# A change to a kernel

A Trainium2 kernel in raw Bass. Each change is traced through the code before it is run; then its result is given, and at the end why.

## The inputs

From the reference program:

~~~python
kernel_name = 'mk_adj_ffn_d1_adj_r2_54eb05'
~~~

The reference program's inputs, by name, type and shape:

~~~text
x: float32 [1354, 256]
adj: float32 [1354, 1354]
L0_gnn_Wq: float32 [256, 2048]
L0_gnn_Wk: float32 [256, 2048]
L0_gnn_Wv: float32 [256, 2048]
L0_gnn_Wout: float32 [2048, 256]
L0_ffn_Wg: float32 [256, 8]
L0_ffn_bg: float32 [8]
L0_ffn_W1: float32 [8, 256, 1024]
L0_ffn_b1: float32 [8, 1024]
L0_ffn_W2: float32 [8, 1024, 256]
L0_ffn_b2: float32 [8, 256]
~~~

## The kernel

This version passes the check below. Parts that the changes do not touch are left out, as marked.

~~~python
from contextlib import ExitStack
import concourse.bass as bass
from concourse import mybir
ALU = mybir.AluOpType
ACT = mybir.ActivationFunctionType
AX = mybir.AxisListType
F32 = mybir.dt.float32
F16 = mybir.dt.float16
I32 = mybir.dt.int32
U32 = mybir.dt.uint32
P = 128
N = 1354
D = 256
H = 8
E = 8
FF = 1024
DT = D // P
FT = FF // P
T = (N + P - 1) // P
TAIL = N - (T - 1) * P
TP = T // 2
NP = T * P
BLOCKS = (2 * N + E * (P - 1)) // P
WIN = N // 8 + 2
PAD = 16
QW = PAD + NP
CH = [(0, 512), (512, 512), (1024, N - 1024)]
PG = [(0, 4), (4, 4), (8, T - 8)]
XR, YR = 4, 4
QUADS = (BLOCKS - 1) // 4
GROUPS = 15
EPS = 1e-5
S_X = 2.0 ** 8
S_W = 2.0 ** 9
S_Q = 2.0 ** 5
S_V = 2.0 ** 8
S_P = 2.0 ** 12
S_H = 2.0 ** 6
S_LOGIT = S_Q * S_Q * 16.0
HALF = 0.5
S_ACC = S_P * S_V
S_G = 2.0 ** 10
assert BLOCKS == 4 * QUADS + 1
MASKED = -1.0e6
class Map:
    def __init__(self, arena):
        self.arena, self.at = arena, 0
    def take(self, cols, dt):
        size = 4 if dt in (F32, I32, U32) else 2
        view = self.arena[:, self.at // 2:(self.at + cols * size) // 2]
        self.at += cols * size
        return view if dt == F16 else view.bitcast(dt)
def build(nc, x, adj, Wq, Wk, Wv, Wout, Wg, bg, W1, b1, W2, b2, out, w_split, yn_rows, mix):
    with ExitStack() as ctx:
        def sb(name, shape, dt):
            return ctx.enter_context(nc.sbuf_tensor(name, shape, dt))
        def sem(name):
            return ctx.enter_context(nc.semaphore(name))
        ARENA = 198528 // 2
        arena = sb("arena", [P, ARENA], F16)
        acc = sb("acc", [P, T, D], F32)
# ... lines 62 to 64 left out
        zero = sb("zero", [P, 1], F32)
        b1T = sb("b1T", [P, E * FT], F32)
# ... lines 67 to 72 left out
        act_dummy = sb("act_dummy", [P, 1], F32)
# ... lines 74 to 80 left out
        wqkv = [m.take(2 * DT * H * D, F16).rearrange("p (s f n) -> p s f n", s=2, f=DT) for _ in range(3)]
        wk_s, wq_s, wv_s = wqkv
        xnT = m.take(2 * DT * NP, F16).rearrange("p (s f n) -> p s f n", s=2, f=DT)
        vT = m.take(2 * DT * QW, F16).rearrange("p (s f n) -> p s f n", s=2, f=DT)
        kT = m.take(2 * DT * QW, F16).rearrange("p (s f n) -> p s f n", s=2, f=DT)
        at_q = m.at
        qT = m.take(2 * DT * QW, F16).rearrange("p (s f n) -> p s f n", s=2, f=DT)
# ... lines 88 to 102 left out
        ROOM = 9
        late = T - -(-ROOM * 1024 // N)
        w_room = bias[:, late:T, :].rearrange("p t n -> p (t n)")
        w_in = [w_room[:, 1024 * c:1024 * (c + 1)] for c in range(ROOM)] + [stage[:, c, :] for c in range(3)]
# ... lines 107 to 123 left out
        row_hot = ynsp.rearrange("p t s d -> p (t s d)")[:, 0:2 * T * P].rearrange("p (k t n) -> p k t n", k=2, t=T)
        block_hot = f.take(2 * T * BLOCKS, F16).rearrange("p (k t j) -> p k t j", k=2, t=T)
        block_id = f.take(2 * T * BLOCKS, F16).rearrange("p (k t j) -> p k t j", k=2, t=T)
        f.at = max(f.at, at_stage)
        wg_sb = f.take(DT * E, F32).rearrange("p (f e) -> p f e", f=DT)
        wg_s = f.take(2 * DT * E, F16).rearrange("p (s f e) -> p s f e", s=2, f=DT)
        bgbc = f.take(E, F32)
        rowok = f.take(T * E, F32).rearrange("p (t e) -> p t e", e=E)
        chosen = f.take((T + 1) * E, F16).rearrange("p (t e) -> p t e", e=E)
        tri = f.take(P, F16)
        ones = f.take(P, F16)
        onesr = f.take(E, F32)
        iota_i = f.take(P, I32)
        iota_f = f.take(P, F32)
        jb_i = f.take(BLOCKS + 1, I32)
        jb_f = f.take(BLOCKS + 1, F32)
        ids_i = f.take(T + 1, I32)
        ids = f.take(T + 1, F32)
        glog = f.take(T * E, F32).rearrange("p (t e) -> p t e", e=E)
        top8 = f.take(T * E, F32).rearrange("p (t e) -> p t e", e=E)
        idx8 = f.take(T * E, U32).rearrange("p (t e) -> p t e", e=E)
        idxf = f.take(T * E, F32).rearrange("p (t e) -> p t e", e=E)
        one = f.take(2 * T * E, F32).rearrange("p (k t e) -> p k t e", k=2, e=E)
        slot_e = f.take(T * E, F32).rearrange("p (t e) -> p t e", e=E)
        pick = f.take(2 * T * E, F32).rearrange("p (k t e) -> p k t e", k=2, e=E)
        slotf = f.take(2 * T, F32).rearrange("p (k t) -> p k t", k=2)
        sloti = f.take(2 * T, I32).rearrange("p (k t) -> p k t", k=2)
        rowi = f.take(2 * T, I32).rearrange("p (k t) -> p k t", k=2)
        rowf = f.take(2 * T, F32).rearrange("p (k t) -> p k t", k=2)
        blockf = f.take(2 * T, F32).rearrange("p (k t) -> p k t", k=2)
        gate = f.take(2 * T, F32).rearrange("p (k t) -> p k t", k=2)
        gate_s = f.take(2 * 2 * T, F16).rearrange("p (s k t) -> p s k t", s=2, k=2)
        gap = f.take(T, F32)
        expgap = f.take(T, F32)
        den = f.take(T, F32)
        countsi = f.take(E, I32)
        padi = f.take(E, I32)
        padf = f.take(E, F32)
        ends = f.take(E, F32)
        base = f.take(E, F32)
        block_gate = f.take(2 * 2 * T * BLOCKS, F16).rearrange("p (s k t j) -> p s k t j", s=2, k=2, t=T)
        spare = f.take(BLOCKS, F32)
        token = f.take(BLOCKS, U32)
# ... lines 167 to 172 left out
        ps = ctx.enter_context(nc.psum_tensor("ps", [P, 8, 512], F32))
        flat = ps[:, :, :].rearrange("p b n -> p (b n)")
        S_BANK = (6, 7, 5)
        T_BANK, O_BANK = 1, 0
        xt_bank = ps[:, 0, 0:D].bitcast(F16)
        ynT_ps = [ps[:, b, 0:D].bitcast(F16) for b in (4, 5, 1, 2)]
        H_BANK, Y_BANK = 1, 3
        glog_ps = ps[:, 6, 0:T * E].rearrange("p (t e) -> p t e", e=E)
        rank = ps[:, 7, 0:(T + 1) * E].rearrange("p (t e) -> p t e", e=E)
        token_ps, gate_ps = ps[:, 4, 0:BLOCKS], ps[:, 5, 0:BLOCKS]
        names = """consts_ready x_tail_zero x_loaded b1_loaded stats_done meanvar_done var_done std_done rstd_done
            xn_ready xT_done xT_hi xT_lo b1_done b1_ready w_hi w_lo
            masks_made masks_ready pads_ready prob_pad
            wo_free wo_loaded wo_hi wo_ready proj_done proj_hi proj_lo
            qk_done logits_done chunkmax_done rowmax_ready shift_ready exp_done t_done p_hi p_lo av_done recip_ready norm_ready acc_done
            stage_free piece_loaded0 piece_loaded1 piece_hi piece_scaled piece_split piece_stored
            stats2_done meanvar2_done var2_done std2_done rstd2_done yn_ready ynsp_hi ynsp_lo ynT_done ynT_ready
            gate_in wg_hi wg_lo gate_done glog_ready top8_ready idx_ready idxf_ready gap_ready expgap_ready den_ready gate1_ready
            gate2_ready gate_ready onehot_ready chosen_ready rank_done countsi_ready padi_ready padf_ready ends_ready
            base_e_ready slot_e_ready pick_ready slotf_ready sloti_ready rowi_ready rowf_ready blockf_ready
# ... lines 193 to 198 left out
        w_loaded = [sem(f"w_loaded{c}") for c in range(12)]
        expert_loaded = [sem(f"expert_loaded{e}") for e in range(E)]
        def head_start(h):
            return 169 * h + h // 4, PAD - (2 * h - 8 * (h // 4))
        assert N // 8 == 169 and N % 8 == 2
        PAIR = (4, 6, 2, 0) * 3 + (2, 0, 4)
        def pair(k):
            b = PAIR[k]
            return ps[:, b:b + 2, :].rearrange("p b (j n) -> p (b j) n", j=2)
        def group_io(k, part, c0):
            if k >= 12:
                a, n = PG[k - 12]
                return vo[:, part, a:a + n, :], pair(k)[:, 0:n, :], S_V / (S_Q * S_W)
            buf, q = (kT, qT, vT)[k // 4], k % 4
            rows = buf[:, part, q // 2, bass.ds(c0, 8 * WIN)].rearrange("p (t b) -> p b t", b=8)
            return rows[:, 4 * (q % 2):4 * (q % 2) + 4, :], pair(k)[:, :, 0:WIN], S_Q / (S_X * S_W)
        def col(buf, t):
            return buf[:, bass.ds(t, 1)]
        def sl(buf, t):
            return buf[:, bass.ds(t, 1), :].rearrange("p t n -> p (t n)")
        W1r = W1.rearrange("e k n -> (e k) n")
        W2r = W2.rearrange("e k n -> (e k) n")
        ADJ = [(0, 1), (1, late), (late, T - 1), (T - 1, T)]
        adj_in = [sem(f"adj_in{k}") for k in range(len(ADJ))]
        def experts_of(eng, i, n=5):
            word = eng.value_load(block_expert[0:1, bass.ds(i, 1)], min_val=0, max_val=E ** 6 - 1)
            return [eng.snap((word // E ** u) % E, min_val=0, max_val=E - 1) for u in range(n)]
        def token_rows(dram, view):
            left = N + P - NP
            return ((dram[0:NP, :].rearrange("(t p) d -> p t d", p=P), view), (dram[NP:N + P, :], view[0:left, 0, :]))
        block = ctx.enter_context(nc.Block())
        @block.sync
        def _(sp):
            sp.wait_ge(s["x_tail_zero"], 1)
            sp.dma_start(acc[:, 0:T - 1, :], x[0:(T - 1) * P, :].rearrange("(t p) d -> p t d", p=P)).then_inc(s["x_loaded"], 16)
            sp.dma_start(acc[0:TAIL, T - 1, :], x[(T - 1) * P:N, :]).then_inc(s["x_loaded"], 16)
            sp.dma_start(b1rows, b1.rearrange("e (f p) -> (e f) p", p=P)).then_inc(s["b1_loaded"], 16)
            for c in range(12):
                w, ft, half = (Wk, Wq, Wv)[c // 4], c // 2 % 2, c % 2
                sp.dma_start(w_in[c], w[ft * P:(ft + 1) * P, half * 1024:(half + 1) * 1024]).then_inc(w_loaded[c], 16)
            def wout(h):
                sp.wait_ge(s["wo_free"], h + 1)
                sp.dma_start(wo_in, Wout[bass.ds(h * D, D), :].rearrange("(f p) n -> p f n", p=P)).then_inc(s["wo_loaded"], 16)
            def expert_weights(e):
                for q in range(4):
                    sp.wait_ge(s["stage_free"], e * 4 + q + 1)
                    if q < 2:
                        src = W1r[bass.ds(e * D + q * P, P), :]
                        dst = stage[:, q % 2, :]
                    else:
                        src = W2r[bass.ds(e * FF + (q - 2) * 512, 512), :].rearrange("(f p) n -> p f n", p=P)
                        dst = stage[:, q % 2, :].rearrange("p (f n) -> p f n", n=D)
                    sp.dma_start(dst, src).then_inc(s[f"piece_loaded{q % 2}"], 16)
# ... lines 252 to 265 left out
            def expert_in(e):
                sp.dma_start(we[:, e, :].rearrange("p (k n) -> p k n", k=4), w_split[e * P:(e + 1) * P, :, :]).then_inc(expert_loaded[e], 16)
            def experts_in(es):
                for e in es:
                    sp.wait_ge(expert_loaded[e], 16)
                    sp.sem_inc(s["experts_ready"], 1)
# ... lines 272 to 277 left out
            sp.wait_ge(s["ynsp_lo"], T)
            for rows, view in token_rows(yn_rows, ynsp.rearrange("p t s d -> p t (s d)")):
                sp.dma_start(rows, view).then_inc(s["yn_stored"], 16)
            sp.wait_ge(s["acc_done"], T * H + 1)
            sp.dma_start(b2bc, b2.partition_broadcast(P)).then_inc(s["b2_loaded"], 16)
            expert_in(5)
            sp.wait_ge(s["base_ready"], 1)
            for rows, view in token_rows(mix, acc[:, :, :]):
                sp.dma_start(rows, view).then_inc(s["base_stored"], 16)
            sp.wait_ge(s["x_in"], 16 * XR)
            expert_in(6)
            expert_in(7)
            experts_in(range(4, E))
            sp.wait_ge(s["mixed"], 16 * BLOCKS)
            sp.dma_start(out[:, :], mix[0:N, :]).then_inc(s["out_stored"], 16)
            sp.wait_ge(s["out_stored"], 16)
        @block.gpsimd
        def _(pool):
            gp = nc.gpsimd
            gp.memset(ident[:], 0.0).then_inc(s["consts_ready"], 1)
            pool.wait_ge(s["consts_ready"], 1)
            gp.affine_select(out=ident[:], in_=ident[:], compare_op=ALU.not_equal, fill=1.0, base=0,
                             pattern=[[-1, P]], channel_multiplier=1).then_inc(s["consts_ready"], 1)
            pool.wait_ge(s["consts_ready"], 2)
            gp.tensor_scalar(ident16[:], ident[:], 1.0, None, ALU.mult).then_inc(s["consts_ready"], 1)
            gp.memset(wscale[:], S_W).then_inc(s["consts_ready"], 1)
            gp.memset(zero[:], 0.0).then_inc(s["consts_ready"], 1)
            gp.memset(prob[:, N:NP], 0.0).then_inc(s["prob_pad"], 1)
            pool.wait_ge(s["w_lo"], ROOM)
            gp.memset(bias[:, T - 1, :], 0.0).then_inc(s["masks_made"], 1)
            pool.wait_ge(s["w_lo"], 12)
            for k, (a, b) in enumerate(ADJ):
                pool.wait_ge(adj_in[k], 16)
                for t in range(a, b):
                    row = bias[:, t, :]
                    gp.tensor_scalar(masked, row, 0.0, HALF * MASKED, ALU.is_equal, ALU.mult).then_inc(s["masks_made"], 1)
                    pool.wait_ge(s["masks_made"], t + 2)
                    gp.tensor_tensor(row, row, masked, ALU.add).then_inc(s["masks_ready"], 1)
                    pool.wait_ge(s["masks_ready"], t + 1)
            pool.wait_ge(s["consts_ready"], 5)
            gp.memset(pool_credit[:], 0.0).then_inc(s["stage_free"], 2)
            with pool.Fori(0, E) as e:
                for q in range(4):
                    n = e * 4 + q
                    src = stage[:, q % 2, :]
                    pool.wait_ge(s[f"piece_loaded{q % 2}"], 32 * e + 16 * (q // 2) + 16)
                    gp.tensor_tensor(src, src, wscale[:].to_broadcast([P, 1024]), ALU.mult).then_inc(s["piece_scaled"], 1)
                    pool.wait_ge(s["piece_scaled"], n + 1)
                    gp.tensor_tensor(split_out[:, 0, :], src, zero[:].to_broadcast([P, 1024]), ALU.add).then_inc(s["piece_hi"], 1)
                    pool.wait_ge(s["piece_hi"], n + 1)
                    gp.tensor_tensor(split_out[:, 1, :], src, split_out[:, 0, :], ALU.subtract).then_inc(s["stage_free"], 1)
                    pool.wait_ge(s["stage_free"], n + 3)
                    a, c = 2 * (q // 2), (q % 2) * 1024
                    dst = w_split[bass.ds(e * P, P), a:a + 2, c:c + 1024]
                    gp.dma_start(dst, split_out).then_inc(s["piece_stored"], 16)
                    pool.wait_ge(s["piece_stored"], 16 * n + 16)
            pool.wait_ge(s["piece_stored"], 16 * 4 * E)
            gp.iota(iota_i, pattern=[[1, P]], base=0, channel_multiplier=0).then_inc(s["route_ints"], 1)
            gp.iota(jb_i, pattern=[[P, BLOCKS + 1]], base=0, channel_multiplier=0).then_inc(s["route_ints"], 1)
            gp.iota(ids_i[:, 0:T], pattern=[[P, T]], base=1, channel_multiplier=1).then_inc(s["route_ints"], 1)
            gp.iota(ids_i[:, T:T + 1], pattern=[[1, 1]], base=N + 1, channel_multiplier=1).then_inc(s["route_ints"], 1)
# ... lines 339 to 342 left out
            gp.memset(onesr, 1.0).then_inc(s["route_consts"], 1)
            pool.wait_ge(s["route_ints"], 7)
            gp.tensor_scalar(iota_f, iota_i, 1.0, None, ALU.mult).then_inc(s["route_consts"], 1)
            gp.tensor_scalar(jb_f, jb_i, 1.0, None, ALU.mult).then_inc(s["route_consts"], 1)
            gp.tensor_scalar(ids, ids_i, 1.0, None, ALU.mult).then_inc(s["route_consts"], 1)
            gp.affine_select(out=rowok, in_=rowok, compare_op=ALU.is_ge, fill=0.0, base=N - 1,
                             pattern=[[-P, T], [0, E]], channel_multiplier=-1).then_inc(s["route_consts"], 1)
            gp.affine_select(out=tri, in_=tri, compare_op=ALU.is_ge, fill=0.0, base=-1,
                             pattern=[[1, P]], channel_multiplier=-1).then_inc(s["route_consts"], 1)
            pool.wait_ge(s["route_consts"], 7)
            gp.tensor_tensor(ids[:, 0:T], ids[:, 0:T], rowok[:, :, 0], ALU.mult).then_inc(s["route_consts"], 1)
            def gather(j):
                gp.indirect_dma_start(xb[:, j % XR, :], None, yn_rows[:, :],
                                      bass.IndirectOffsetOnAxis(ap=token[:, j:j + 1], axis=0)).then_inc(s["x_in"], 16)
            pool.wait_ge(s["token_ready"], 1)
            pool.wait_ge(s["yn_stored"], 32)
            pool.wait_ge(s["gate_done"], 1)
            for j in range(XR):
                if j > 0:
                    pool.wait_ge(s["x_in"], 16 * j)
                gather(j)
            pool.wait_ge(s["base_stored"], 32)
            for j in range(BLOCKS):
                if j + XR < BLOCKS:
                    pool.wait_ge(s["ex_T"], j + 1)
                    pool.wait_ge(s["x_in"], 16 * (j + XR))
                    gather(j + XR)
                pool.wait_ge(s["ys_ready"], j + 1)
                if j > 0:
                    pool.wait_ge(s["mixed"], 16 * j)
                gp.indirect_dma_start(mix[:, :], bass.IndirectOffsetOnAxis(ap=token[:, j:j + 1], axis=0), yb[:, j % YR, :], None,
                                      compute_op=ALU.add).then_inc(s["mixed"], 16)
        @block.scalar
        def _(act):
            A = nc.scalar
            def copy(dst, src, scale):
                return A.activation(dst, src, ACT.Copy, scale=scale)
            act.wait_ge(s["var_done"], 1)
            A.activation(std[:], std[:], ACT.Sqrt).then_inc(s["std_done"], 1)
            for k in range(TP + 1):
                w = 2 * P if k < TP else P
                act.wait_ge(s["xT_done"], k + 1)
                copy(xnT[:, 0, :, 2 * P * k:2 * P * k + w], ps[:, k, 0:2 * w].rearrange("p (f n) -> p f n", f=DT), S_X
                     ).then_inc(s["xT_hi"], 1)
            act.wait_ge(s["consts_ready"], 5)
            A.activation(act_dummy[:], zero[:], ACT.Exp)
            def weights_hi(chunks):
                for c in chunks:
                    act.wait_ge(w_loaded[c], 16)
                    copy(wqkv[c // 4][:, 0, (c // 2) % 2, (c % 2) * 1024:(c % 2 + 1) * 1024], w_in[c], S_W).then_inc(s["w_hi"], 1)
            def probs(h, t):
                i = h * T + t
                act.wait_ge(s["shift_ready"], i + 1)
                A.activation(prob[:, 0:N], logits, ACT.Exp, bias=shift[:], scale=1.0 / HALF,
                             accum_out=col(sums, t)).then_inc(s["exp_done"], 1)
            def probs_hi(i):
                for g_, (c0, k) in enumerate(PG):
                    act.wait_ge(s["t_done"], 3 * i + g_ + 1)
                    copy(probT[:, 0, c0 * P:(c0 + k) * P], ps[:, T_BANK + g_, 0:k * P], S_P).then_inc(s["p_hi"], 1)
            def head(h, first=False, last=False):
                _, c0 = head_start(h)
                for k in range(GROUPS):
                    if k == 4 and first:
                        weights_hi(range(8, 12))
                    if k == 8:
                        act.wait_ge(s["wo_loaded"], 16 * h + 16)
                        copy(wo_s[:, 0, :, :], wo_in, S_W).then_inc(s["wo_hi"], 1)
                    if k == 12:
                        probs(h, 0)
                    act.wait_ge(s["proj_done"], GROUPS * h + k + 1)
                    dst, src, scale = group_io(k, 0, c0)
                    copy(dst, src, scale).then_inc(s["proj_hi"], 1)
                with act.Fori(0, T - 1) as t:
                    i = h * T + t
                    probs_hi(i)
                    probs(h, t + 1)
                if last:
                    act.wait_ge(s["var2_done"], 1)
                    A.activation(std[:, 0:T - 1], std[:, 0:T - 1], ACT.Sqrt).then_inc(s["std2_done"], 1)
                probs_hi(h * T + T - 1)
            weights_hi(range(8))
            head(0, first=True)
            with act.Fori(1, H - 1) as h:
                head(h)
            act.wait_ge(s["gate_in"], 32)
            copy(wg_s[:, 0, :, :], wg_sb, S_W).then_inc(s["wg_hi"], 1)
            head(H - 1, last=True)
            for t in range(T + 2):
                if t == 5:
                    act.wait_ge(s["var2_done"], 2)
                    A.activation(std[:, T - 1:T], std[:, T - 1:T], ACT.Sqrt).then_inc(s["std2_done"], 1)
                    A.activation(act_dummy[:], zero[:], ACT.Exp)
                if t < T:
                    act.wait_ge(s["yn_ready"], t + 1)
                    copy(ynsp[:, t, 0, :], yn[:, t, :], S_X).then_inc(s["ynsp_hi"], 1)
                if t >= 2:
                    act.wait_ge(s["ynT_done"], t - 1)
                    copy(ynT[:, t - 2, :, :, :].rearrange("p s f n -> p (s f n)"), ynT_ps[(t - 2) % 4], 1.0).then_inc(s["ynT_ready"], 1)
            act.wait_ge(s["gap_ready"], 1)
            A.activation(expgap, gap, ACT.Exp).then_inc(s["expgap_ready"], 1)
            A.activation(act_dummy[:], zero[:], ACT.Gelu)
            def gelu(j, e):
                for ft in range(FT):
                    if ft % 4 == 0:
                        act.wait_ge(s["ex_h"], 2 * j + ft // 4 + 1)
                        act.wait_ge(s["ex_h_lo"], 2 * j + ft // 4 + 1)
                    last = A.activation(hid[:, ft * P:(ft + 1) * P], flat[:, 512 * H_BANK + ft * P:512 * H_BANK + (ft + 1) * P],
                                        ACT.Gelu, bias=b1T[:, bass.ds(e * FT + ft, 1)], scale=1.0 / (S_X * S_W))
                    if ft % 4 == 3:
                        last.then_inc(s["gelu_done"], 1)
            act.wait_ge(s["block_expert_ready"], 1)
            gelu(0, experts_of(A, 0)[0])
            with act.Fori(0, QUADS) as i:
# ... lines 456 to 459 left out
        def _(dve):
            V = nc.vector
            def row_stats(tag, t):
                return V.bn_stats(stats[:, t, :], acc[:, t, :]).then_inc(s["stats%s_done" % tag], 1)
            def row_vars(tag, a, b, eps):
                dve.wait_ge(s["stats%s_done" % tag], b)
                for t in range(a, b):
                    V.bn_aggr(meanvar[:, t, :], stats[:, t, :]).then_inc(s["meanvar%s_done" % tag], 1)
                dve.wait_ge(s["meanvar%s_done" % tag], b)
                V.tensor_scalar(std[:, a:b], meanvar[:, a:b, 1], eps, None, ALU.add).then_inc(s["var%s_done" % tag], 1)
            def row_scales(tag, a, b, n):
                dve.wait_ge(s["std%s_done" % tag], n)
                V.reciprocal(rstd[:, a:b], std[:, a:b]).then_inc(s["rstd%s_done" % tag], 1)
                dve.wait_ge(s["rstd%s_done" % tag], n)
            def normalise(dst, t):
                return V.tensor_scalar(dst[:, t, :], acc[:, t, :], meanvar[:, t, 0:1], rstd[:, t:t + 1], ALU.subtract, ALU.mult)
            V.memset(acc[:, T - 1, :], 0.0).then_inc(s["x_tail_zero"], 1)
            dve.wait_ge(s["x_loaded"], 32)
            for t in range(T):
                row_stats("", t)
            row_vars("", 0, T, EPS)
            row_scales("", 0, T, 1)
            for t in range(T):
                normalise(xn, t).then_inc(s["xn_ready"], 1)
            for k in range(TP + 1):
                w = 2 * P if k < TP else P
                dve.wait_ge(s["xT_hi"], k + 1)
                V.scalar_tensor_tensor(xnT[:, 1, :, 2 * P * k:2 * P * k + w], ps[:, k, 0:2 * w].rearrange("p (f n) -> p f n", f=DT),
                                       S_X, xnT[:, 0, :, 2 * P * k:2 * P * k + w], ALU.mult, ALU.subtract).then_inc(s["xT_lo"], 1)
            dve.wait_ge(s["b1_done"], 1)
            V.tensor_copy(b1T[:], ps[:, 6, 0:E * FT]).then_inc(s["b1_ready"], 1)
            V.memset(qT[:, :, :, PAD + N - 8:QW], 0.0).then_inc(s["pads_ready"], 1)
            V.memset(vT[:, :, :, PAD + N - 8:QW], 0.0).then_inc(s["pads_ready"], 1)
            def weights_lo(chunks):
                for c in chunks:
                    w = wqkv[c // 4][:, :, (c // 2) % 2, (c % 2) * 1024:(c % 2 + 1) * 1024]
                    dve.wait_ge(s["w_hi"], c + 1)
                    V.scalar_tensor_tensor(w[:, 1, :], w_in[c], S_W, w[:, 0, :], ALU.mult, ALU.subtract).then_inc(s["w_lo"], 1)
            def row_logits(h, t, c):
                i = h * T + t
                c0, w = CH[c]
                dve.wait_ge(s["qk_done"], 3 * i + c + 1)
                if c == 0:
                    dve.wait_ge(s["masks_ready"], t + 1)
                V.scalar_tensor_tensor(logits[:, c0:c0 + w], ps[:, S_BANK[c], 0:w], HALF / S_LOGIT,
                                       bias[:, bass.ds(t, 1), c0:c0 + w].rearrange("p t n -> p (t n)"),
                                       ALU.mult, ALU.add).then_inc(s["logits_done"], 1)
            def row_max(h, t, c):
                c0, w = CH[c]
                dve.wait_ge(s["logits_done"], 3 * (h * T + t) + c + 1)
                V.tensor_reduce(chunkmax[:, c:c + 1], logits[:, c0:c0 + w], AX.X, ALU.max).then_inc(s["chunkmax_done"], 1)
            def row_shift(h, t):
                i = h * T + t
                dve.wait_ge(s["chunkmax_done"], 3 * i + 3)
                V.tensor_reduce(col(rowmax, t), chunkmax[:, 0:3], AX.X, ALU.max).then_inc(s["rowmax_ready"], 1)
                dve.wait_ge(s["rowmax_ready"], i + 1)
                V.tensor_scalar(shift[:], col(rowmax, t), -1.0 / HALF, None, ALU.mult).then_inc(s["shift_ready"], 1)
            def probs_lo(i, g_):
                c0, k = PG[g_]
                dve.wait_ge(s["p_hi"], 3 * i + g_ + 1)
                V.scalar_tensor_tensor(probT[:, 1, c0 * P:(c0 + k) * P], ps[:, T_BANK + g_, 0:k * P], S_P,
                                       probT[:, 0, c0 * P:(c0 + k) * P], ALU.mult, ALU.subtract).then_inc(s["p_lo"], 1)
            def gather_rows(h, t):
                i = h * T + t
                V.reciprocal(recip[:], col(sums, t)).then_inc(s["recip_ready"], 1)
                dve.wait_ge(s["recip_ready"], i + 1)
                V.scalar_tensor_tensor(norm[:], col(rowmax, t), 0.5 * HALF * MASKED, recip[:], ALU.is_gt, ALU.mult).then_inc(s["norm_ready"], 1)
                dve.wait_ge(s["norm_ready"], i + 1)
                dve.wait_ge(s["av_done"], i + 1)
                V.scalar_tensor_tensor(sl(acc, t), ps[:, O_BANK, 0:D], norm[:], sl(acc, t), ALU.mult, ALU.add).then_inc(s["acc_done"], 1)
            def expert_inputs(t):
                if t < T:
                    normalise(yn, t).then_inc(s["yn_ready"], 1)
                if t >= 1:
                    dve.wait_ge(s["ynsp_hi"], t)
                    V.scalar_tensor_tensor(ynsp[:, t - 1, 1, :], yn[:, t - 1, :], S_X, ynsp[:, t - 1, 0, :],
                                           ALU.mult, ALU.subtract).then_inc(s["ynsp_lo"], 1)
# ... lines 537 to 549 left out
            def head(h, first=False, last=False):
                _, c0 = head_start(h)
                for k in range(GROUPS):
                    if k == 4 and first:
                        weights_lo(range(8, 12))
                        dve.wait_ge(s["xn_ready"], T)
                        V.tensor_scalar(acc[:, :, :], acc[:, :, :], S_ACC, None, ALU.mult).then_inc(s["acc_done"], 1)
                    if k == 8:
                        dve.wait_ge(s["wo_hi"], h + 1)
                        V.scalar_tensor_tensor(wo_s[:, 1, :, :], wo_in, S_W, wo_s[:, 0, :, :], ALU.mult, ALU.subtract).then_inc(s["wo_free"], 1)
                    if k == 12:
                        for c in range(3):
                            row_logits(h, 0, c)
                            row_max(h, 0, c)
                        row_shift(h, 0)
                    dve.wait_ge(s["proj_hi"], GROUPS * h + k + 1)
                    hi, src, scale = group_io(k, 0, c0)
                    lo, _, _ = group_io(k, 1, c0)
                    V.scalar_tensor_tensor(lo, src, scale, hi, ALU.mult, ALU.subtract).then_inc(s["proj_lo"], 1)
                if last:
                    tile(h, 0)
                with dve.Fori(1 if last else 0, T - 1) as t:
                    tile(h, t)
                    if last:
                        V.bn_stats(sl(stats, t - 1), sl(acc, t - 1)).then_inc(s["stats2_done"], 1)
                if last:
                    dve.wait_ge(s["acc_done"], T * H)
                    row_stats("2", T - 2)
                    row_vars("2", 0, T - 1, EPS * S_ACC * S_ACC)
                    for g_ in range(3):
                        probs_lo(h * T + T - 1, g_)
                    row_scales("2", 0, T - 1, 1)
                    for t in range(5):
                        expert_inputs(t)
                    gather_rows(h, T - 1)
                    dve.wait_ge(s["acc_done"], T * H + 1)
                    row_stats("2", T - 1)
                    row_vars("2", T - 1, T, EPS * S_ACC * S_ACC)
                    for t in range(5, T - 1):
                        expert_inputs(t)
                    row_scales("2", T - 1, T, 2)
                    for t in range(T - 1, T + 1):
                        expert_inputs(t)
                else:
                    for g_ in range(3):
                        probs_lo(h * T + T - 1, g_)
                    gather_rows(h, T - 1)
            V.memset(dve_credit[:, 0:1], 0.0).then_inc(s["wo_free"], 1)
            weights_lo(range(8))
            head(0, first=True)
            with dve.Fori(1, H - 1) as h:
                head(h)
            dve.wait_ge(s["gate_in"], 32)
            dve.wait_ge(s["wg_hi"], 1)
            V.scalar_tensor_tensor(wg_s[:, 1, :, :], wg_sb, S_W, wg_s[:, 0, :, :], ALU.mult, ALU.subtract).then_inc(s["wg_lo"], 1)
            head(H - 1, last=True)
            dve.wait_ge(s["gate_done"], 1)
            V.scalar_tensor_tensor(glog, glog_ps, 1.0 / (S_X * S_W), bgbc.unsqueeze(1).to_broadcast([P, T, E]),
                                   ALU.mult, ALU.add).then_inc(s["glog_ready"], 1)
            dve.wait_ge(s["glog_ready"], 1)
# ... lines 610 to 615 left out
            dve.wait_ge(s["idx_ready"], T)
            V.tensor_copy(idxf, idx8).then_inc(s["idxf_ready"], 1)
            dve.wait_ge(s["route_consts"], 8)
            dve.wait_ge(s["idxf_ready"], 1)
            for k in range(2):
                V.tensor_tensor(one[:, k, :, :], iota_f[:, 0:E].unsqueeze(1).to_broadcast([P, T, E]),
                                idxf[:, :, k:k + 1].to_broadcast([P, T, E]), ALU.is_equal).then_inc(s["onehot_ready"], 1)
            dve.wait_ge(s["onehot_ready"], 2)
            V.tensor_tensor(chosen[:, 0:T, :], one[:, 0, :, :], one[:, 1, :, :], ALU.add).then_inc(s["chosen_ready"], 1)
# ... lines 625 to 650 left out
            dve.wait_ge(s["rowi_ready"], 1)
            V.tensor_copy(rowf, rowi).then_inc(s["rowf_ready"], 1)
            dve.wait_ge(s["rowf_ready"], 1)
            dve.wait_ge(s["yn_stored"], 32)
            V.tensor_tensor(blockf, slotf, rowf, ALU.subtract).then_inc(s["blockf_ready"], 1)
            dve.wait_ge(s["blockf_ready"], 1)
            for k in range(2):
                V.tensor_tensor(block_hot[:, k, :, :], jb_f[:, 0:BLOCKS].unsqueeze(1).to_broadcast([P, T, BLOCKS]),
                                blockf[:, k, :].unsqueeze(2).to_broadcast([P, T, BLOCKS]), ALU.is_equal).then_inc(s["block_hot_ready"], 1)
            for k in range(2):
                dve.wait_ge(s["block_hot_ready"], k + 1)
                V.tensor_tensor(block_id[:, k, :, :], block_hot[:, k, :, :],
                                ids[:, 0:T].unsqueeze(2).to_broadcast([P, T, BLOCKS]), ALU.mult).then_inc(s["block_id_ready"], 1)
                V.tensor_tensor(row_hot[:, k, :, :], iota_f.unsqueeze(1).to_broadcast([P, T, P]),
                                rowf[:, k, :].unsqueeze(2).to_broadcast([P, T, P]), ALU.is_equal).then_inc(s["row_hot_ready"], 1)
            V.tensor_tensor(jcmp[0:1, :, :], jb_f[0:1, :].unsqueeze(2).to_broadcast([1, BLOCKS + 1, E]),
                            ends[0:1, :].unsqueeze(1).to_broadcast([1, BLOCKS + 1, E]), ALU.is_ge).then_inc(s["jcmp_ready"], 1)
            dve.wait_ge(s["token_done"], 1)
            V.scalar_tensor_tensor(spare, token_ps, 0.0, ids[:, T:T + 1].to_broadcast([P, BLOCKS]), ALU.is_equal, ALU.mult
# ... lines 670 to 678 left out
            for u in range(4, -1, -1):
                dst = block_expert[0:1, :] if u == 0 else jword[0:1, :]
                V.scalar_tensor_tensor(dst, word, float(E), jexp[0:1, u:u + 4 * QUADS - 3:4], ALU.mult, ALU.add
                                       ).then_inc(s["block_expert_ready" if u == 0 else "jmin_ready"], 1)
                if u > 0:
                    dve.wait_ge(s["jmin_ready"], 6 - u)
# ... lines 685 to 692 left out
            for a in range(2):
                for k in range(2):
                    V.tensor_tensor(block_gate[:, a, k, :, :], block_hot[:, k, :, :],
                                    gate_s[:, a, k, :].unsqueeze(2).to_broadcast([P, T, BLOCKS]), ALU.mult).then_inc(s["block_gate_ready"], 1)
            def x_parts(j):
                dve.wait_ge(s["ex_T"], j + 1)
                V.tensor_copy(xT.rearrange("p s f n -> p (s f n)"), xt_bank).then_inc(s["ex_x"], 1)
            def w1_low(j, place, e):
                dve.wait_ge(s["experts_ready"], e + 1)
                V.tensor_copy(w1_lo[:, place, :, :].rearrange("p f n -> p (f n)"), w1_s[1][:, bass.ds(e, 1), :, :].rearrange("p e f n -> p (e f n)")
                              ).then_inc(s["ex_w"], 1)
            def h_parts(j):
                for half in range(2):
                    src = hid[:, 512 * half:512 * (half + 1)]
                    hi, lo = (hT[:, k, 4 * half:4 * half + 4, :].rearrange("p f n -> p (f n)") for k in range(2))
                    dve.wait_ge(s["gelu_done"], 2 * j + half + 1)
                    V.tensor_scalar(hi, src, S_H, None, ALU.mult).then_inc(s["ex_h_hi"], 1)
                    dve.wait_ge(s["ex_h_hi"], 2 * j + half + 1)
                    V.scalar_tensor_tensor(lo, src, S_H, hi, ALU.mult, ALU.subtract).then_inc(s["ex_h_lo"], 1)
            def y_rows(j, place, e, ring_used=True):
                if ring_used:
                    dve.wait_ge(s["mixed"], 16 * (j - YR + 1))
                dve.wait_ge(s["ex_o"], j + 1)
                V.scalar_tensor_tensor(yb[:, place, :], ps[:, Y_BANK, 0:D], 1.0 / (S_H * S_W), sl(b2bc, e),
                                       ALU.mult, ALU.add).then_inc(s["y_sum"], 1)
                dve.wait_ge(s["y_sum"], j + 1)
                V.tensor_scalar(yb[:, place, :], yb[:, place, :], col(slot_gate, j), None, ALU.mult).then_inc(s["ys_ready"], 1)
            def quad(i, first=False, last=False):
                e = experts_of(V, i, 6)
                for u in range(4):
                    j = 4 * i + u + 1
                    if not (last and u == 3):
                        x_parts(j + 1)
                        w1_low(j + 1, u % 2, e[u + 2])
                    y_rows(j - 1, u % YR, e[u], not first)
                    h_parts(j)
                if last:
                    y_rows(j, 4 % YR, e[4])
            V.memset(dve_credit[:, 1:2], 0.0).then_inc(s["ex_h_lo"], 2)
            dve.wait_ge(s["b2_loaded"], 16)
            dve.wait_ge(s["block_expert_ready"], 1)
            e = experts_of(V, 0, 2)[1]
            x_parts(0)
            V.scalar_tensor_tensor(acc[:, :, :], acc[:, :, :], 1.0 / S_ACC, yn, ALU.mult, ALU.add).then_inc(s["base_ready"], 1)
            dve.wait_ge(s["base_ready"], 1)
            x_parts(1)
# ... lines 739 to 748 left out
        def _(pe):
            M = nc.tensor
            def three(dst, lhs, rhs, start, stop):
                for n, (a, b) in enumerate(((0, 0), (0, 1), (1, 0))):
                    last = M.matmul(dst, lhs(a), rhs(b), start=start and n == 0, stop=stop and n == 2)
                return last
            def transposed(src, ready, done):
                for k in range(TP + 1):
                    tiles = 2 if k < TP else 1
                    for j in range(tiles):
                        pe.wait_ge(ready, 2 * k + j + 1)
                        for ft in range(DT):
                            last = M.transpose(ps[:, k, (ft * tiles + j) * P:(ft * tiles + j + 1) * P],
                                               src[:, 2 * k + j, ft * P:(ft + 1) * P], ident[:])
                    last.then_inc(done, 1)
            pe.wait_ge(s["consts_ready"], 3)
            transposed(xn, s["xn_ready"], s["xT_done"])
            pe.wait_ge(s["b1_loaded"], 16)
            M.transpose(ps[:, 6, 0:E * FT], b1rows, ident[0:E * FT, 0:E * FT]).then_inc(s["b1_done"], 1)
            def project(h, k, first=False):
                w, dst_dt, half = (wk_s, wq_s, wv_s)[k // 4], k // 2 % 2, k % 2
                t0, _ = head_start(h)
                if first and k % 4 == 0:
                    pe.wait_ge(s["w_lo"], k + 4)
                if k >= 4:
                    pe.wait_ge(s["proj_lo"], GROUPS * h + k - 3)
                elif not first and k < 2:
                    pe.wait_ge(s["logits_done"], 3 * T * h)
                elif not first:
                    pe.wait_ge(s["acc_done"], T * h + 1)
                dst = pair(k)
                for j in range(4):
                    b = 4 * half + j
                    for ft in range(DT):
                        last = three(dst[:, j, 0:WIN], lambda a: w[:, a, ft, b * D + dst_dt * P:b * D + (dst_dt + 1) * P],
                                     lambda c: xnT[:, c, ft, bass.ds(t0, WIN)], ft == 0, ft == DT - 1)
                last.then_inc(s["proj_done"], 1)
# ... lines 786 to 798 left out
            def scores(h, t, c, first=False):
                c0, w = CH[c]
                if not first:
                    pe.wait_ge(s["logits_done"], 3 * (h * T + t) + c - 2)
                at = t * P + PAD
                for ft in range(DT):
                    last = three(ps[:, S_BANK[c], 0:w], lambda a: qT[:, a, ft, bass.ds(at, P)] if not first else qT[:, a, ft, PAD:PAD + P],
                                 lambda b: kT[:, b, ft, PAD + c0:PAD + c0 + w], ft == 0, ft == DT - 1)
                last.then_inc(s["qk_done"], 1)
            def transposes(h, t, g_):
                i = h * T + t
                if g_ == 0:
                    pe.wait_ge(s["exp_done"], i + 1)
                c0, n = PG[g_]
                for j in range(n):
                    last = M.transpose(ps[:, T_BANK + g_, j * P:(j + 1) * P], prob[:, (c0 + j) * P:(c0 + j + 1) * P], ident[:])
                last.then_inc(s["t_done"], 1)
            def attend(h, t):
                i = h * T + t
                pe.wait_ge(s["acc_done"], i + 1)
                for g_, (c0, n) in enumerate(PG):
                    pe.wait_ge(s["p_lo"], 3 * i + g_ + 1)
                    for c in range(c0, c0 + n):
                        k = P if c < T - 1 else TAIL
                        last = three(ps[:, O_BANK, 0:D], lambda a: probT[0:k, a, c * P:(c + 1) * P],
                                     lambda b: vo[0:k, b, c, :], c == 0, c == T - 1)
                last.then_inc(s["av_done"], 1)
            pe.wait_ge(s["xT_lo"], TP + 1)
            pe.wait_ge(s["b1_ready"], 1)
            pe.wait_ge(s["pads_ready"], 2)
            def head(h, first=False, last=False):
                for k in range(2, 12):
                    project(h, k, first)
                pe.wait_ge(s["proj_lo"], GROUPS * h + 10)
                for c in range(3):
                    scores(h, 0, c, first=True)
                pe.wait_ge(s["wo_free"], h + 2)
                for k in range(12, 15):
                    project_out(h, k)
                with pe.Fori(0, T - 1) as t:
                    scores(h, t + 1, 0)
                    scores(h, t + 1, 1)
                    pe.wait_ge(s["proj_lo"], GROUPS * h + GROUPS)
                    for g_ in range(3):
                        transposes(h, t, g_)
                    scores(h, t + 1, 2)
                    attend(h, t)
                if not last:
                    project(h + 1, 0)
                for g_ in range(3):
                    transposes(h, T - 1, g_)
                if not last:
                    project(h + 1, 1)
                attend(h, T - 1)
            project(0, 0, True)
            project(0, 1, True)
            head(0, first=True)
            with pe.Fori(1, H - 1) as h:
                head(h)
            head(H - 1, last=True)
            pe.wait_ge(s["wg_lo"], 1)
            for t in range(T + 1):
                if t < T:
                    pe.wait_ge(s["ynsp_lo"], t + 1)
                    if t >= 4:
# ... lines 864 to 887 left out
            def block_T(j, place, first=False):
                pe.wait_ge(s["x_in"], 16 * (j + 1))
                if not first:
                    pe.wait_ge(s["ex_x"], j)
                for q in range(2 * DT):
                    last = M.transpose(xt_bank[:, q * P:(q + 1) * P], xb[:, place, q * P:(q + 1) * P], ident16[:])
                last.then_inc(s["ex_T"], 1)
            def w1_part(e, place, a, k, ft):
                if a == 1 and place is not None:
                    return w1_lo[:, place, k, ft * P:(ft + 1) * P]
                return w1_s[a][:, bass.ds(e, 1), k, ft * P:(ft + 1) * P].rearrange("p e n -> p (e n)")
            def block_H(j, e, place, first=False):
# ... lines 900 to 903 left out
                for half in range(2):
                    if not first:
                        pe.wait_ge(s["gelu_done"], 2 * j - 1 + half)
                    for ft in range(4 * half, 4 * half + 4):
                        for k in range(DT):
                            last = three(flat[:, 512 * H_BANK + ft * P:512 * H_BANK + (ft + 1) * P],
                                         lambda a: w1_part(e, place, a, k, ft),
                                         lambda b: xT[:, b, k, :], k == 0, k == DT - 1)
                    last.then_inc(s["ex_h"], 1)
            def block_O(j, e, first=False):
                if not first:
                    pe.wait_ge(s["ys_ready"], j)
                for ft in range(FT):
                    if ft % 4 == 0:
                        pe.wait_ge(s["ex_h_lo"], 2 * j + ft // 4 + 3)
                    last = three(ps[:, Y_BANK, 0:D], lambda a: hT[:, a, ft, :],
                                 lambda b: w2_s[b][:, bass.ds(e, 1), ft, :].rearrange("p e n -> p (e n)"), ft == 0, ft == FT - 1)
                last.then_inc(s["ex_o"], 1)
            def quad(i, first=False, last=False):
                e = experts_of(M, i)
                for u in range(4):
# ... lines 925 to 946 left out
_INS = ["x", "adj", "L0_gnn_Wq", "L0_gnn_Wk", "L0_gnn_Wv", "L0_gnn_Wout", "L0_ffn_Wg", "L0_ffn_bg",
        "L0_ffn_W1", "L0_ffn_b1", "L0_ffn_W2", "L0_ffn_b2"]
def kernel(**inputs):
# ... lines 950 to 955 left out
    for name in _INS:
        a = _np.ascontiguousarray(inputs[name])
        arrays[f"in_{name}_dram"] = a
        args.append(nc.dram_tensor(f"in_{name}_dram", a.shape, _mybir.dt.from_np(a.dtype), kind="ExternalInput").ap())
    args.append(nc.dram_tensor("out_0_dram", (N, D), F32, kind="ExternalOutput").ap())
    args.append(nc.dram_tensor("w_split_dram", (E * P, 4, 2048), F16, kind="Internal").ap())
    args.append(nc.dram_tensor("yn_rows_dram", (N + P, 2 * D), F16, kind="Internal").ap())
    args.append(nc.dram_tensor("mix_dram", (N + P, D), F32, kind="Internal").ap())
# ... lines 964 to 967 left out
~~~

## The check

Each version is built for the chip and then run in the instruction-level simulator with its race detector on. The run must end, and the outputs must be finite and agree with the reference within bounds. A version can fail by a data race, a semaphore race, a deadlock, NaN or inf, wrong values, a read of memory that it has not written, or a refusal by the build. The simulator fills memory that was never written with NaN and refuses most reads of bytes that still belong to an earlier tile. The race detector takes semaphore waits and drains, with what follows from them, as order. Queue order serves between TensorE's matmuls and transposes, except in the row-tile case below; on another engine it does not order a compute instruction's write after an earlier compute instruction's read, whatever the distance. It also counts as data races, when nothing orders them, two engines on one PSUM bank and 32-partition quadrant, reads included; two matmuls from different row tiles of one tiling mode into one bank and quadrant; and two Pool instructions in which different Q7 cores both read or both write the same 16 partitions, the cores being counted from each operand's start partition. A wait on an engine's compute instruction covers its earlier compute instructions. Most reads of SBUF or PSUM bytes last written under another tensor's name are refused, padding included.

## Change 1, to the kernel above

~~~diff
--- before.py
+++ after.py
@@ -134,23 +134,23 @@
         ones = f.take(P, F16)
         onesr = f.take(E, F32)
         iota_i = f.take(P, I32)
-        iota_f = f.take(P, F32)
+        iota_f = f.take(P, F16)
         jb_i = f.take(BLOCKS + 1, I32)
-        jb_f = f.take(BLOCKS + 1, F32)
+        jb_f = f.take(BLOCKS + 1, F16)
         ids_i = f.take(T + 1, I32)
-        ids = f.take(T + 1, F32)
+        ids = f.take(T + 1, F16)
         glog = f.take(T * E, F32).rearrange("p (t e) -> p t e", e=E)
         top8 = f.take(T * E, F32).rearrange("p (t e) -> p t e", e=E)
         idx8 = f.take(T * E, U32).rearrange("p (t e) -> p t e", e=E)
-        idxf = f.take(T * E, F32).rearrange("p (t e) -> p t e", e=E)
+        idxf = f.take(T * E, F16).rearrange("p (t e) -> p t e", e=E)
         one = f.take(2 * T * E, F32).rearrange("p (k t e) -> p k t e", k=2, e=E)
         slot_e = f.take(T * E, F32).rearrange("p (t e) -> p t e", e=E)
         pick = f.take(2 * T * E, F32).rearrange("p (k t e) -> p k t e", k=2, e=E)
         slotf = f.take(2 * T, F32).rearrange("p (k t) -> p k t", k=2)
         sloti = f.take(2 * T, I32).rearrange("p (k t) -> p k t", k=2)
         rowi = f.take(2 * T, I32).rearrange("p (k t) -> p k t", k=2)
-        rowf = f.take(2 * T, F32).rearrange("p (k t) -> p k t", k=2)
-        blockf = f.take(2 * T, F32).rearrange("p (k t) -> p k t", k=2)
+        rowf = f.take(2 * T, F16).rearrange("p (k t) -> p k t", k=2)
+        blockf = f.take(2 * T, F16).rearrange("p (k t) -> p k t", k=2)
         gate = f.take(2 * T, F32).rearrange("p (k t) -> p k t", k=2)
         gate_s = f.take(2 * 2 * T, F16).rearrange("p (s k t) -> p s k t", s=2, k=2)
         gap = f.take(T, F32)
@@ -180,7 +180,7 @@
         glog_ps = ps[:, 6, 0:T * E].rearrange("p (t e) -> p t e", e=E)
         rank = ps[:, 7, 0:(T + 1) * E].rearrange("p (t e) -> p t e", e=E)
         token_ps, gate_ps = ps[:, 4, 0:BLOCKS], ps[:, 5, 0:BLOCKS]
-        names = """consts_ready x_tail_zero x_loaded b1_loaded stats_done meanvar_done var_done std_done rstd_done
+        names = """consts_ready x_tail_zero x_loaded0 x_loaded b1_loaded stats_done meanvar_done var_done std_done rstd_done
             xn_ready xT_done xT_hi xT_lo b1_done b1_ready w_hi w_lo
             masks_made masks_ready pads_ready prob_pad
             wo_free wo_loaded wo_hi wo_ready proj_done proj_hi proj_lo
@@ -230,7 +230,8 @@
         @block.sync
         def _(sp):
             sp.wait_ge(s["x_tail_zero"], 1)
-            sp.dma_start(acc[:, 0:T - 1, :], x[0:(T - 1) * P, :].rearrange("(t p) d -> p t d", p=P)).then_inc(s["x_loaded"], 16)
+            sp.dma_start(acc[:, 0:TP, :], x[0:TP * P, :].rearrange("(t p) d -> p t d", p=P)).then_inc(s["x_loaded0"], 16)
+            sp.dma_start(acc[:, TP:T - 1, :], x[TP * P:(T - 1) * P, :].rearrange("(t p) d -> p t d", p=P)).then_inc(s["x_loaded"], 16)
             sp.dma_start(acc[0:TAIL, T - 1, :], x[(T - 1) * P:N, :]).then_inc(s["x_loaded"], 16)
             sp.dma_start(b1rows, b1.rearrange("e (f p) -> (e f) p", p=P)).then_inc(s["b1_loaded"], 16)
             for c in range(12):
@@ -284,7 +285,7 @@
             sp.wait_ge(s["base_ready"], 1)
             for rows, view in token_rows(mix, acc[:, :, :]):
                 sp.dma_start(rows, view).then_inc(s["base_stored"], 16)
-            sp.wait_ge(s["x_in"], 16 * XR)
+            sp.wait_ge(s["x_in"], 16 * (XR + 1))
             expert_in(6)
             expert_in(7)
             experts_in(range(4, E))
@@ -361,14 +362,15 @@
                 if j > 0:
                     pool.wait_ge(s["x_in"], 16 * j)
                 gather(j)
-            pool.wait_ge(s["base_stored"], 32)
             for j in range(BLOCKS):
                 if j + XR < BLOCKS:
                     pool.wait_ge(s["ex_T"], j + 1)
                     pool.wait_ge(s["x_in"], 16 * (j + XR))
                     gather(j + XR)
                 pool.wait_ge(s["ys_ready"], j + 1)
-                if j > 0:
+                if j == 0:
+                    pool.wait_ge(s["base_stored"], 32)
+                else:
                     pool.wait_ge(s["mixed"], 16 * j)
                 gp.indirect_dma_start(mix[:, :], bass.IndirectOffsetOnAxis(ap=token[:, j:j + 1], axis=0), yb[:, j % YR, :], None,
                                       compute_op=ALU.add).then_inc(s["mixed"], 16)
@@ -474,8 +476,11 @@
             def normalise(dst, t):
                 return V.tensor_scalar(dst[:, t, :], acc[:, t, :], meanvar[:, t, 0:1], rstd[:, t:t + 1], ALU.subtract, ALU.mult)
             V.memset(acc[:, T - 1, :], 0.0).then_inc(s["x_tail_zero"], 1)
-            dve.wait_ge(s["x_loaded"], 32)
             for t in range(T):
+                if t == 0:
+                    dve.wait_ge(s["x_loaded0"], 16)
+                if t == TP:
+                    dve.wait_ge(s["x_loaded"], 32)
                 row_stats("", t)
             row_vars("", 0, T, EPS)
             row_scales("", 0, T, 1)
@@ -486,10 +491,6 @@
                 dve.wait_ge(s["xT_hi"], k + 1)
                 V.scalar_tensor_tensor(xnT[:, 1, :, 2 * P * k:2 * P * k + w], ps[:, k, 0:2 * w].rearrange("p (f n) -> p f n", f=DT),
                                        S_X, xnT[:, 0, :, 2 * P * k:2 * P * k + w], ALU.mult, ALU.subtract).then_inc(s["xT_lo"], 1)
-            dve.wait_ge(s["b1_done"], 1)
-            V.tensor_copy(b1T[:], ps[:, 6, 0:E * FT]).then_inc(s["b1_ready"], 1)
-            V.memset(qT[:, :, :, PAD + N - 8:QW], 0.0).then_inc(s["pads_ready"], 1)
-            V.memset(vT[:, :, :, PAD + N - 8:QW], 0.0).then_inc(s["pads_ready"], 1)
             def weights_lo(chunks):
                 for c in chunks:
                     w = wqkv[c // 4][:, :, (c // 2) % 2, (c % 2) * 1024:(c % 2 + 1) * 1024]
@@ -595,7 +596,12 @@
                         probs_lo(h * T + T - 1, g_)
                     gather_rows(h, T - 1)
             V.memset(dve_credit[:, 0:1], 0.0).then_inc(s["wo_free"], 1)
-            weights_lo(range(8))
+            weights_lo(range(4))
+            dve.wait_ge(s["b1_done"], 1)
+            V.tensor_copy(b1T[:], ps[:, 6, 0:E * FT]).then_inc(s["b1_ready"], 1)
+            V.memset(qT[:, :, :, PAD + N - 8:QW], 0.0).then_inc(s["pads_ready"], 1)
+            V.memset(vT[:, :, :, PAD + N - 8:QW], 0.0).then_inc(s["pads_ready"], 1)
+            weights_lo(range(4, 8))
             head(0, first=True)
             with dve.Fori(1, H - 1) as h:
                 head(h)
@@ -724,8 +730,11 @@
                     if not (last and u == 3):
                         x_parts(j + 1)
                         w1_low(j + 1, u % 2, e[u + 2])
+                    if last and u == 3:
+                        h_parts(j)
                     y_rows(j - 1, u % YR, e[u], not first)
-                    h_parts(j)
+                    if not (last and u == 3):
+                        h_parts(j)
                 if last:
                     y_rows(j, 4 % YR, e[4])
             V.memset(dve_credit[:, 1:2], 0.0).then_inc(s["ex_h_lo"], 2)
@@ -824,8 +833,6 @@
                                      lambda b: vo[0:k, b, c, :], c == 0, c == T - 1)
                 last.then_inc(s["av_done"], 1)
             pe.wait_ge(s["xT_lo"], TP + 1)
-            pe.wait_ge(s["b1_ready"], 1)
-            pe.wait_ge(s["pads_ready"], 2)
             def head(h, first=False, last=False):
                 for k in range(2, 12):
                     project(h, k, first)
@@ -851,6 +858,8 @@
                     project(h + 1, 1)
                 attend(h, T - 1)
             project(0, 0, True)
+            pe.wait_ge(s["b1_ready"], 1)
+            pe.wait_ge(s["pads_ready"], 2)
             project(0, 1, True)
             head(0, first=True)
             with pe.Fori(1, H - 1) as h:
@@ -912,7 +921,7 @@
                     last.then_inc(s["ex_h"], 1)
             def block_O(j, e, first=False):
                 if not first:
-                    pe.wait_ge(s["ys_ready"], j)
+                    pe.wait_ge(s["y_sum"], j)
                 for ft in range(FT):
                     if ft % 4 == 0:
                         pe.wait_ge(s["ex_h_lo"], 2 * j + ft // 4 + 3)
~~~

### Trace

1. The diff, hunk by hunk.
- `iota_f`, `jb_f`, `ids`, `idxf`, `rowf`, `blockf` become F16, so later `f.take` offsets move down.
- `x_loaded0` is added to the names.
- The x load is split: `acc[:, 0:TP]` on `x_loaded0`, `acc[:, TP:T-1]` and the tail on `x_loaded`.
- SP waits for `x_in` 16*(XR+1) before experts 6 and 7.
- Pool waits for `base_stored` later, inside j == 0.
- DVE waits per half for x.
- The `b1T` copy and the pad memsets move behind `weights_lo(range(4))`.
- In the last quad at u == 3, `h_parts(j)` moves ahead of `y_rows(j - 1)`; this touches `hT`, `hid`, `yb` and bank 3.
- PE waits for `b1_ready` and `pads_ready` between `project(0, 0)` and `project(0, 1)`.
- `block_O` waits on `y_sum` instead of `ys_ready`.

2. F16 values. T = 11, TP = 5, BLOCKS = (2708 + 1016) // 128 = 29. `ids` reaches at most 1355 + 127 = 1482, below 2048, so exact. `jb_f` reaches 29*128 = 3712; multiples of 128 there are exact. `blockf = slotf - rowf` is a multiple of 128 within that range. `iota_f` and `rowf` stay at or below 127, and `idxf` at or below 7. Comparisons run in fp32 inside VectorE, so equality keeps its meaning; `ends` stays F32 against an exact `jb_f`. Values are unharmed.

3. Layout. Savings are 256 + 60 + 24 + 176 + 44 + 44 = 604 bytes, and each new size is a multiple of 4, so the F32 and I32 views behind them stay aligned. Constants made during attention (`iota_i` to `ids`) lie inside the span they filled before. Buffers behind them move down and are written after `gate_done`. No neighbour below them is entered. `ids` in place against `rowok` still follows `route_consts` 7.

4. The x load. The first DMA covers rows 0 to 639 into tiles 0 to 4, the second rows 640 to 1279 into tiles 5 to 9, the third the tail. `x_loaded0` reaches 16 by one DMA only; `x_loaded` reaches 32 only when both of its DMAs are complete. DVE reads tile 0 after `x_loaded0` 16 and tile 5 after `x_loaded` 32. `x_tail_zero` still precedes the tail. Sound.

5. Does the new `x_in` 80 wait deadlock SP? The fifth increment comes from `gather(4)`, which needs `ex_T` 1 and `x_in` 64. SP has already passed `base_ready`, and DVE raises that after `x_parts(0)`, which waits for `ex_T` 1. Nothing from experts 6 or 7 is needed. `gather(4)` overwrites `xb[:, 0]`, whose reader `block_T(0)` is covered by `ex_T` 1. No cycle.

6. Scatter into `mix`. At j = 0 Pool waits for `ys_ready` 1 and then `base_stored` 32 before the accumulating DMA. Both base DMAs are complete, and later scatters chain on `mixed`. `ys_ready` 1 does not depend on `base_stored`. Closed.

7. b1 and the pads. `project(0, 0)` writes `pair(0)`, banks 4 and 5, while DVE may copy bank 6; the banks are disjoint. Their xT readers are done by `xT_lo` 6. `project(0, 1)` writes banks 6 and 7 and now follows `b1_ready`. Pads of `qT` and `vT` are next written from k = 4 on, behind `pads_ready` 2. `project(0, 0)` needs `w_lo` 4, which DVE gives before waiting for `b1_done`, and PE raises `b1_done` before all that. No cycle. Pool's `w_lo` 9 still lies behind the moved lines.

8. `block_O` waits `y_sum` j. The bank 3 reader of `y_rows(j - 1)` is the instruction that raises `y_sum`; the second one touches only `yb` and `slot_gate`. For j = 28 the count 28 is reached by `y_rows(27)`, so bank 3 is safe.

9. The reordered tail. QUADS = 7, so the last quad has i = 6, u = 3, j = 28. Before: `y_rows(27)` waited `dve.wait_ge(s["ex_o"], j + 1)`, that is 28, hence `block_O(27)` had finished reading `hT`; only then did `h_parts(28)` write `hT`. Now the only waits of `h_parts(28)` on another engine are for `gelu_done` 57 and 58. `hT` has one slot: `hT[:, k, 4 * half:4 * half + 4, :]`, read by `block_O` as `hT[:, a, ft, :]`. What else covers `block_O(27)`?

10. `gelu(28)` waits `ex_h` 57 and `ex_h_lo` 57. The latter, with the credit of 2, stands for `h_parts(27)`'s first half and says nothing of `ex_o` 28. `ex_h` 57 comes from `block_H(28)`. If PE issues `block_O(27)` before `block_H(28)`, matmuls completing in order would cover the read; otherwise nothing does. PE's `quad` body is left out.

11. The printed waits bear on that order. `block_H(j)` waits `gelu_done` 2*j - 1 + half, the release of the H bank by `gelu(j - 1)`. If `block_O(j - 1)` stood first, its `ex_h_lo` waits (2j + 1, 2j + 2) would already imply `h_parts(j - 1)` and those gelus, making the wait pointless. The same holds for gelu's own `ex_h_lo` wait. DVE's `x_parts(j + 1)` ahead of `y_rows(j - 1)` also fits PE running H(j), T(j + 1), O(j - 1). That pipeline hides gelu behind H.

12. Under that order: H(28) raises `ex_h` 57, ACT raises `gelu_done` 57, and DVE writes `hT` first half while O(27) may still be queued or reading it. No semaphore orders this write after that read. For j up to 27 the old order stands, `y_rows` first, so only the last block is exposed. The race detector needs only the missing order. No hang follows: O(28) needs `ex_h_lo` 59 and `y_sum` 28, both reachable.

13. Weighing. The dtype, load, b1, gather and `y_sum` edits close. The removed cover of `hT` by `ex_o` 28 stays open on every printed line and is saved only if the unseen PE quad issues `block_O(27)` ahead of `block_H(28)`, which the redundant waits speak against. The forecast is a data race on `hT` in the last quad, with some doubt from the omitted body.

Verdict before the run: it fails with a data race (chance of passing: 36 in 100).

### Result

The version failed with a data race.

~~~text
RaceCondition: Single-core race (core 0)
WRITE(arena) without proper synchronization with prior op READ(arena) which is PE instruction #10658, but this WRITE is only synchronized with PE instructions through #10632.
Prior Instruction I-8857 :  PE Matmult out=[dt.float32@ps_set+1536:[[4096, 128], [1, 256]]] in=[dt.float16@arena_set:R[PE_tmp_8855][[99264, 128], [1, 256]], dt.float16@arena_set+88576:[[99264, 128], [1, 128]]] start_tensor_calc=False stop_tensor_calc=False tile_size=(128, 128) tile_position=(0, 0) 
Current Instruction I-3089 : DVE TensorScalarPtr wait:S[gelu_done]>=57 out=[dt.float16@arena_set+88576:[[99264, 128], [1, 512]]] in=[dt.float32@arena_set+43264:[[49632, 128], [1, 512]], 64] op0=AluOpType.mult reverse0=False op1=AluOpType.bypass reverse1=False apply_transpose=False is_tensor_scalar_addr=False is_scalar_tensor_tensor=False is_tensor_tensor_scan=False negate_second_output=False  update:S[ex_h_hi]++1
~~~

## Trying a fix

Steps 9 and 12 found it. `gelu_done` 57 covers PE only through #10632, `block_H(28)`'s first half; #10658, a `block_O(27)` matmul into bank 3 (`ps` + 1536), reads `hT` at `arena` + 88576, which `h_parts(28)` overwrites. The moved `h_parts(j)` needs `ex_o` 28 first.

~~~diff
--- before.py
+++ after.py
@@ -732,4 +732,5 @@
                         w1_low(j + 1, u % 2, e[u + 2])
                     if last and u == 3:
+                        dve.wait_ge(s["ex_o"], j)
                         h_parts(j)
                     y_rows(j - 1, u % YR, e[u], not first)
~~~

`ex_o` 28 is raised by the last matmul of `block_O(27)`, so both halves of `hT` are free before DVE writes. No cycle: `block_O(27)` needs `y_sum` 27 and `ex_h_lo` up to 58, both given before the wait. `block_O(28)` raises `ex_o` only after `y_sum` 28, hence after it. The remaining risk is a later fault in the last scatters or in the values from the F16 indices, which step 2 found exact. Chance of passing: 91 in 100.

The patched version passed the check.

The run confirms the wait on `ex_o` 28; the patched version was not run on a chip. The patch cures the fault and keeps `h_parts(28)` ahead of `y_rows(27)`. It gives up any overlap of `h_parts(28)` with `block_O(27)`: `ex_o` is raised once per block, so even the first half of `hT` is written only after all of the block's reads. That #10658 belongs to `block_O(27)` follows from the printed waits, provided that PE's left-out calls run `block_O` once per block and in order: `y_rows(26)` had already waited for `ex_o` 27, and `block_O(28)` waits for `ex_h_lo` 59, which is raised after this write. The other hunks passed together; none was tested alone.

## Why change 1 failed

The deciding rule is the check's: a write must be ordered after another engine's earlier read of the same bytes by a semaphore wait or a drain, with what follows from them. Before the change, `y_rows(27)` ran first on DVE, and its `dve.wait_ge(s["ex_o"], j + 1)` protected the single `hT` buffer for the `h_parts(28)` behind it.

The Trainium skill's architecture page says engines run in parallel and synchronize only through semaphores. A chip could therefore overwrite `hT` before block 27 has used it and give wrong rows; not run.

The trace in hindsight. Steps 9, 10 and 12 hold and decided it: the lost cover, what `ex_h_lo` 57 leaves open, and the early write. Step 11 inferred PE's order from apparently redundant waits, since `quad` and part of `block_H` are left out. The message bears that inference out: a bank 3 matmul reading `hT` stands after the last PE instruction that the write is synchronized with. The patched version keeps the F16 tables, split x load, moved b1 and pad lines, later `base_stored` wait and `y_sum` wait, so what steps 2 to 8 closed met no objection from the checker.

To carry over. When two calls on one engine are swapped, list the waits inside the call that used to run first and ask which later reads and writes they protected. Here `y_rows` held the `ex_o` wait that released the single `hT` buffer for `h_parts`.
